# A change to a kernel

A Trainium2 kernel in Tile for eight cores. Each change is traced through the code before it is run; then its result is given, and at the end why.

## The inputs

From the reference program:

~~~python
kernel_name = 'mk_seq_postln_d1_jaxref_r8_0adee2'
~~~

The reference program's inputs, by name, type and shape, before any split over the cores:

~~~text
L0_attn_x: bfloat16 [4, 1024, 128]
L0_attn_Wq: bfloat16 [128, 128]
L0_attn_Wk: bfloat16 [128, 128]
L0_attn_Wv: bfloat16 [128, 128]
L0_attn_Wo: bfloat16 [128, 128]
L0_attn_Wg1: bfloat16 [128, 8]
L0_attn_Wg2: bfloat16 [8, 128]
L0_attn_ln_w: bfloat16 [128]
L0_attn_ln_b: bfloat16 [128]
L0_ffn_gate_w: bfloat16 [128, 8]
L0_ffn_Wg: bfloat16 [8, 128, 352]
L0_ffn_Wu: bfloat16 [8, 128, 352]
L0_ffn_Wd: bfloat16 [8, 352, 128]
L0_ffn_Sg: bfloat16 [128, 176]
L0_ffn_Su: bfloat16 [128, 176]
L0_ffn_Sd: bfloat16 [176, 128]
~~~

## The kernel

This version passes the check below.

~~~python
import numpy as np
import ml_dtypes
import concourse.bass as bass
import concourse.tile as tile
from concourse import mybir
from concourse.libnrt import (
    PhysicalAddress,
    get_dma_mask_from_physical,
    logical_to_physical_core_id,
)
BF = mybir.dt.bfloat16
FH = mybir.dt.float16
F32 = mybir.dt.float32
U32 = mybir.dt.uint32
ACT = mybir.ActivationFunctionType
ALU = mybir.AluOpType
EPS = 1e-5
NE = 8
NI = 352
NG = 2
TG = 256
NCH = 2
SC = 64.0
def input_shard_spec():
    return {"L0_attn_x": (("core_a", "core_b"), None, None)}
def _rope_tables():
    d = 8
    inv = 1.0 / 10000.0 ** (np.arange(0, d, 2, dtype=np.float32) / np.float32(d))
    pos = np.arange(1024, dtype=np.float32)
    ang = (pos[:, None] * inv[None, :].astype(np.float32)).astype(np.float32)
    cos = np.concatenate([np.cos(ang), np.cos(ang)], axis=-1)
    sin = np.concatenate([-np.sin(ang), np.sin(ang)], axis=-1)
    t = np.stack([cos, sin], axis=0).reshape(2, 2, 4, 128, 8) / 8.0
    own = t.transpose(1, 3, 0, 2, 4)
    pre = np.stack([np.zeros_like(own[0]), own[0]])
    t = np.stack([pre, own], axis=2).reshape(256, 128)
    return np.ascontiguousarray(t).astype(np.float16)
def _consts():
    ident = np.eye(128, dtype=np.float32)
    m = np.arange(128) % 64
    causal = (np.arange(64)[None, :] >= m[:, None]).astype(np.float32)
    p = np.arange(128)
    bd = (p[:, None] // 8 == p[None, :] // 8).astype(np.float32)
    cen = ident - 1.0 / 128
    return np.concatenate([ident, causal, bd, cen], axis=1).astype(np.float16)
def _identb():
    return np.eye(128, dtype=np.float32).astype(ml_dtypes.bfloat16)
def _consts32():
    p = np.arange(128)
    maskj = (((p[:, None] % 32) // 8) == np.arange(4)[None, :]).astype(np.float32)
    half = np.stack([(p < 64) * 0.5, (p >= 64) * 0.5], axis=1).astype(np.float32)
    iota8 = np.tile(np.arange(8, dtype=np.float32)[None, :], (128, 1))
    return np.concatenate([maskj, half, iota8], axis=1).astype(np.float32)
class _Ordered:
    def __init__(self, tc, engine):
        self._tc, self._engine = tc, engine
    def __getattr__(self, name):
        f = getattr(self._engine, name)
        if not callable(f):
            return f
        def call(*args, **kw):
            r = f(*args, **kw)
            if isinstance(r, bass.BassInstruction):
                self._tc.keep_in_program_order(r)
            return r
        return call
class _OrderedCore:
    def __init__(self, tc):
        self._nc = tc.nc
        for e in ("tensor", "vector", "scalar", "gpsimd"):
            setattr(self, e, _Ordered(tc, getattr(tc.nc, e)))
    def __getattr__(self, name):
        return getattr(self._nc, name)
def kernel(tc, ins, outs):
    nc = _OrderedCore(tc)
    out = outs[0]
    x = ins["L0_attn_x"]
    Wq, Wk, Wv, Wo = (ins["L0_attn_" + n] for n in ("Wq", "Wk", "Wv", "Wo"))
    Wg1, Wg2 = ins["L0_attn_Wg1"], ins["L0_attn_Wg2"]
    ln_w, ln_b = ins["L0_attn_ln_w"], ins["L0_attn_ln_b"]
    gate_w = ins["L0_ffn_gate_w"]
    Wg, Wu, Wd = ins["L0_ffn_Wg"], ins["L0_ffn_Wu"], ins["L0_ffn_Wd"]
    Sg, Su, Sd = ins["L0_ffn_Sg"], ins["L0_ffn_Su"], ins["L0_ffn_Sd"]
    rope_d = nc.inline_tensor(_rope_tables(), name="rope_tab")
    const_d = nc.inline_tensor(_consts(), name="const_tab")
    identb_d = nc.inline_tensor(_identb(), name="identb_tab")
    const32_d = nc.inline_tensor(_consts32(), name="const32_tab")
    with (
        tc.sbuf_pool(name="w", bufs=1) as wp,
        tc.sbuf_pool(name="a", bufs=2) as ap,
        tc.sbuf_pool(name="h", bufs=4) as hp,
        tc.psum_pool(name="px", bufs=4) as px,
        tc.psum_pool(name="py", bufs=3) as py,
        tc.psum_pool(name="pd", bufs=1) as pd,
        tc.tile_pool(name="dr", bufs=1, space=bass.MemoryType.DRAM) as dr,
    ):
        pp_ = [px, py]
        cb_d = dr.tile([16, 128], FH, name="cb_d")
        x_all = wp.tile([128, 2, 4, 128], BF, name="x_all")
        rope = wp.tile([128, 2, 2, 4, 8], FH, name="rope")
        cst = wp.tile([128, 448], FH, name="cst")
        identb = wp.tile([128, 128], BF, name="identb")
        cst32 = wp.tile([128, 14], F32, name="cst32")
        wall = wp.tile([128, 384], BF, name="wall")
        w12 = wp.tile([128, 128], FH, name="w12")
        wo_sb = wp.tile([128, 128], BF, name="wo_sb")
        wg1_sb = wp.tile([128, 8], BF, name="wg1_sb")
        wg2_sb = wp.tile([8, 128], BF, name="wg2_sb")
        lnw_sb = wp.tile([128, 1], BF, name="lnw_sb")
        lnb_sb = wp.tile([128, 1], BF, name="lnb_sb")
        gw_sb = wp.tile([128, 8], BF, name="gw_sb")
        wg_sb = wp.tile([128, 24 * 128], BF, name="wg_sb")
        wu_sb = wp.tile([128, 24 * 128], BF, name="wu_sb")
        wd_sb = wp.tile([128, 24, 128], BF, name="wd_sb")
        recv = [wp.tile([64 if g else 128, 8, 256], BF, name=f"recv{g}") for g in range(3)]
        fz = wp.tile([128, 256], BF, name="fz")
        nc.vector.memset(fz[:], 0.0)
        warm = wp.tile([128, 1], F32, name="warm")
        nc.vector.memset(warm[:], 0.0)
        nfill = [0]
        def fill(n):
            nfill[0] += 1
            ft = pd.tile([128, 512], F32, name=f"fill{nfill[0]}", tag="d")
            for _ in range(n):
                nc.tensor.matmul(ft[:, 0:256], lhsT=fz[:, 0:128], rhs=fz[:, 0:256], start=True, stop=True)
        nc.vector.memset(recv[0][:], 0.0)
        nc.sync.dma_start(
            out=x_all[:], in_=x[0].rearrange("(h p c) e -> p h c e", h=2, c=4)
        )
        nc.scalar.dma_start(out=identb[:], in_=identb_d[:, :])
        nc.scalar.activation(warm[:], warm[:], ACT.Silu)
        nc.gpsimd.dma_start(out=wall[:, 0:128], in_=Wq[:, :])
        nc.sync.dma_start(out=wall[:, 128:256], in_=Wk[:, :])
        ppe = nc.tensor.partition_id()
        hpe = ppe % 2
        pid = nc.sync.partition_id()
        nc.scalar.dma_start(out=wall[:, 256:384], in_=Wv[:, :])
        nc.scalar.dma_start(out=cst[:], in_=const_d[:, :])
        nc.gpsimd.dma_start(out=wo_sb[:], in_=Wo[:, :])
        nc.sync.dma_start(
            out=rope[:].rearrange("p a b c e -> p (a b c e)"),
            in_=rope_d[bass.ds((pid % 2) * 128, 128), :],
        )
        nc.gpsimd.dma_start(out=lnw_sb[:], in_=ln_w[:].rearrange("(p o) -> p o", o=1))
        nc.sync.dma_start(out=cst32[:], in_=const32_d[:, :])
        nc.gpsimd.dma_start(out=wg1_sb[:], in_=Wg1[:, :])
        nc.sync.dma_start(out=wg2_sb[:], in_=Wg2[:, :])
        nc.sync.dma_start(out=lnb_sb[:], in_=ln_b[:].rearrange("(p o) -> p o", o=1))
        nc.sync.dma_start(out=gw_sb[:], in_=gate_w[:, :])
        nc.vector.memset(wg_sb[:, 176:256], 0.0)
        nc.vector.memset(wu_sb[:, 176:256], 0.0)
        nc.vector.memset(wd_sb[:, 1, :], 0.0)
        for j in (1, 2):
            nc.vector.memset(recv[j][:], 0.0)
        nc.sync.dma_start(out=wg_sb[:, 0:176], in_=Sg[:, :])
        nc.sync.dma_start(out=wu_sb[:, 0:176], in_=Su[:, :])
        nc.sync.dma_start(out=wd_sb[:, 0, :], in_=Sd[0:128, :])
        nc.sync.dma_start(out=wd_sb[0:48, 1, :], in_=Sd[128:176, :])
        wdf = Wd[:, :, :].rearrange("e i h -> (e i) h")
        for hlf in range(2):
            es = slice(4 * hlf, 4 * hlf + 4)
            cs = slice(256 + 1408 * hlf, 256 + 1408 * hlf + 1408)
            nc.sync.dma_start(
                out=wg_sb[:, cs].rearrange("p (e i) -> p e i", e=4),
                in_=Wg[es, :, :].rearrange("e p i -> p e i"),
            )
            nc.sync.dma_start(
                out=wu_sb[:, cs].rearrange("p (e i) -> p e i", e=4),
                in_=Wu[es, :, :].rearrange("e p i -> p e i"),
            )
            nc.sync.dma_start(
                out=wd_sb[:, 2 + 11 * hlf : 13 + 11 * hlf, :],
                in_=wdf[1408 * hlf : 1408 * hlf + 1408, :].rearrange("(k p) h -> p k h", p=128),
            )
        ident = cst[:, 0:128]
        causal = cst[:, 128:192]
        bdm = cst[:, 192:320]
        cen = cst[:, 320:448]
        maskj = cst32[:, 0:4]
        half5 = cst32[:, 4:6]
        iota8 = cst32[:, 6:14]
        eps3 = wp.tile([128, 1], F32, name="eps3")
        nc.gpsimd.memset(eps3[:], EPS)
        nhalf = wp.tile([128, 4], F32, name="nhalf")
        nc.gpsimd.memset(nhalf[:], -0.5)
        r1 = [wp.tile([128, NCH, 132], F32, name=f"r1{g}") for g in range(NG)]
        for g in range(NG):
            nc.gpsimd.memset(r1[g][:, :, 128:129], float(np.sqrt(128 * EPS)))
        lnw32 = wp.tile([128, 1], F32, name="lnw32")
        w1f = wp.tile([128, 128], F32, name="w1f")
        cen32 = wp.tile([128, 128], F32, name="cen32")
        nc.gpsimd.tensor_copy(lnw32[:], lnw_sb[:])
        nc.gpsimd.tensor_scalar(
            out=w1f[:], in0=wo_sb[:], scalar1=lnw32[:, 0:1], scalar2=None, op0=ALU.mult
        )
        nc.gpsimd.tensor_copy(cen32[:], cen)
        xflat = x_all[:].rearrange("p h c e -> p (h c e)")
        xTg = [wp.tile([128, TG], BF, name=f"xT{g}") for g in range(NG)]
        xpT = wp.tile([128, 512], BF, name="xpT")
        fill(6)
        x_ps = px.tile([128, 4, 128], BF, name="x_ps", tag="mm")
        for c in range(4):
            nc.tensor.transpose(x_ps[:, c, :], xflat[:, bass.ds(hpe * 512 + c * 128, 128)], identb[:])
        for g in range(NG):
            nc.vector.tensor_copy(
                xTg[g][:].rearrange("e (p c) -> e p c", c=4),
                x_ps[:, :, g * 64 : (g + 1) * 64].rearrange("e c p -> e p c"),
            )
        def prefix_x():
            xp_ps = py.tile([128, 4, 128], BF, name="xp_ps", tag="mm")
            for c in range(4):
                nc.tensor.transpose(xp_ps[:, c, :], x_all[:, 0, c, :], identb[:])
            nc.scalar.copy(
                xpT[:].rearrange("e (p c) -> e p c", c=4), xp_ps[:].rearrange("e c p -> e p c")
            )
        qk = [wp.tile([128, NCH, 2, 128], FH, name=f"qk{g}") for g in range(NG)]
        v2 = [wp.tile([128, NCH, 2, 128], FH, name=f"v2{g}") for g in range(NG)]
        gt = [wp.tile([128, NCH, 128], FH, name=f"gt{g}") for g in range(NG)]
        qkr = [wp.tile([128, NCH, 2, 128], FH, name=f"qkr{g}") for g in range(NG)]
        def proj(g):
            for c in range(NCH):
                if c:
                    yield
                pj = pp_[g].tile([128, 384], F32, name=f"pj{g}{c}", tag="mm")
                o = c * 128
                nc.tensor.matmul(pj[:], lhsT=xTg[g][:, o : o + 128], rhs=wall[:], start=True, stop=True)
                nc.scalar.activation(
                    qk[g][:, c].rearrange("p a e -> p (a e)"), pj[:, 0:256], ACT.Silu
                )
                pjs[g].append(pj)
        pjs = [[], []]
        def v2_act(g, cs):
            for c in cs:
                for c2 in range(2):
                    nc.scalar.activation(
                        v2[g][:, c, c2, :], pjs[g][c][:, 256:384], ACT.Copy, scale=half5[:, c2 : c2 + 1]
                    )
        def v2_dve(g):
            for c in range(NCH):
                if c:
                    yield
                nc.vector.tensor_tensor(
                    out=v2[g][:, c],
                    in0=pjs[g][c][:, 256:384].unsqueeze(1).broadcast_to([128, 2, 128]),
                    in1=half5.unsqueeze(2).broadcast_to([128, 2, 128]),
                    op=ALU.mult,
                )
        def rope_apply(eng, eng2, dst, src, which, cs, rep, nm, mid=False, eng0=None):
            nch = cs.stop - cs.start
            cosb = rope[:, which, 0, cs, :].unsqueeze(2).broadcast_to([128, nch, rep, 8])
            sinv = rope[:, which, 1, cs, :]
            ta = wp.tile([128, nch, rep, 8], FH, name="ta" + nm)
            tb = wp.tile([128, nch, rep, 8], FH, name="tb" + nm)
            s3 = src.rearrange("p c (h d) -> p c h d", d=8)
            (eng0 or eng).tensor_tensor(out=ta[:], in0=s3, in1=cosb, op=ALU.mult)
            for hh in range(2):
                if hh == 1 and mid:
                    yield
                eng.tensor_tensor(
                    out=tb[:, :, :, 4 * hh : 4 * hh + 4],
                    in0=s3[:, :, :, 4 - 4 * hh : 8 - 4 * hh],
                    in1=sinv[:, :, 4 * hh : 4 * hh + 4].unsqueeze(2).broadcast_to([128, nch, rep, 4]),
                    op=ALU.mult,
                )
            if eng2 is not eng:
                yield
            eng2.tensor_tensor(
                out=dst.rearrange("p c (h d) -> p c h d", d=8), in0=ta[:], in1=tb[:], op=ALU.add
            )
        kp = [wp.tile([128, 2, 128], FH, name=f"kp{hf}") for hf in range(2)]
        vp = wp.tile([128, 4, 128], FH, name="vp")
        kpr = [wp.tile([128, 2, 128], FH, name=f"kpr{hf}") for hf in range(2)]
        def prefix_proj():
            for hf in range(2):
                if hf:
                    yield
                pp = py.tile([128, 2, 256], F32, name=f"pp{hf}", tag="mm")
                cs = slice(2 * hf, 2 * hf + 2)
                for c in range(2):
                    o = (2 * hf + c) * 128
                    nc.tensor.matmul(
                        pp[:, c, :], lhsT=xpT[:, o : o + 128], rhs=wall[:, 128:384], start=True, stop=True
                    )
                nc.scalar.activation(kp[hf][:], pp[:, :, 0:128], ACT.Silu)
                pps.append(pp)
        pps = []
        def prefix_v():
            for hf in range(2):
                if hf:
                    yield
                nc.scalar.activation(
                    vp[:, 2 * hf : 2 * hf + 2, :], pps[hf][:, :, 128:256], ACT.Copy, scale=0.5
                )
        aT = wp.tile([128, 128], F32, name="aT")
        w2 = wp.tile([128, 128], FH, name="w2")
        xb = [wp.tile([128, NCH, 128], F32, name=f"xb{g}") for g in range(NG)]
        bcol = wp.tile([128, 128], FH, name="bcol")
        def prep_w12():
            w1t_ps = pd.tile([8, 128], BF, name="w1t_ps", tag="d")
            nc.tensor.transpose(w1t_ps[:], wg1_sb[:], identb[:])
            w1t = wp.tile([8, 128], BF, name="w1t")
            nc.scalar.copy(w1t[:], w1t_ps[:])
            yield
            w12_ps = pd.tile([128, 128], F32, name="w12_ps", tag="d")
            nc.tensor.matmul(w12_ps[:], lhsT=w1t[:], rhs=wg2_sb[:], start=True, stop=True)
            nc.scalar.copy(w12[:], w12_ps[:])
        def gates(g):
            g_ps = px.tile([128, NCH, 128], F32, name=f"g_ps{g}", tag="mm")
            for c in range(NCH):
                o = c * 128
                nc.tensor.matmul(
                    g_ps[:, c, :], lhsT=xTg[g][:, o : o + 128], rhs=w12[:], start=True, stop=True
                )
            nc.scalar.activation(gt[g][:], g_ps[:], ACT.Tanh, scale=0.5)
        def prep_wo():
            aT_ps = pd.tile([128, 128], F32, name="aT_ps", tag="d")
            nc.tensor.matmul(aT_ps[:], lhsT=w1f[:], rhs=cen32[:], start=True, stop=True)
            nc.scalar.copy(aT[:], aT_ps[:])
            yield
            b_ps = pd.tile([128, 1], F32, name="b_ps", tag="d")
            nc.tensor.matmul(b_ps[:], lhsT=wo_sb[:], rhs=lnb_sb[:], start=True, stop=True)
            nc.scalar.copy(bcol[:], b_ps[:, 0:1].broadcast_to([128, 128]))
        def prep_wo2():
            w2_ps = pd.tile([128, 128], F32, name="w2_ps", tag="d")
            nc.tensor.matmul(w2_ps[:], lhsT=aT[:], rhs=cen32[:], start=True, stop=True)
            nc.scalar.activation(w2[:], w2_ps[:], ACT.Copy, scale=SC)
        def prep_xb(g):
            xb_ps = py.tile([128, NCH, 128], F32, name=f"xb_ps{g}", tag="mm")
            for c in range(NCH):
                nc.tensor.matmul(
                    xb_ps[:, c, :], lhsT=xTg[g][:, c * 128 : (c + 1) * 128], rhs=cen,
                    start=(c == 0), stop=False,
                )
                nc.tensor.matmul(
                    xb_ps[:, c, :], lhsT=bcol[:], rhs=cen, start=False, stop=(c == NCH - 1)
                )
            nc.scalar.copy(xb[g][:], xb_ps[:])
        x2T = [wp.tile([128, TG], FH, name=f"x2T{g}") for g in range(NG)]
        cw = [wp.tile([128, 8, NCH], FH, name=f"cw{g}") for g in range(NG)]
        xc = [wp.tile([128, 4 if g else 8, TG], FH, name=f"xc{g}") for g in range(NG)]
        xh = [wp.tile([128, 4, 128], FH, name=f"xh{hv}") for hv in range(2)]
        s_sbs, s_bds = {}, {}
        def states(g):
            s_ps = px.tile([128, 4, 32], F32, name=f"s_ps{g}", tag="mm")
            terms = [(kpr[c // 2][:, c % 2], vp[:, c], 4) for c in range(4)]
            for gg in range(g):
                terms += [(qkr[gg][:, c, 1], v2[gg][:, c, c2], 4) for c in range(NCH) for c2 in range(2)]
            terms += [(qkr[g][:, i // 2, 1], v2[g][:, i // 2, i % 2], 3 - i) for i in range(3)]
            for i, (kk, vv, n) in enumerate(terms):
                if i == len(terms) - 3 and g:
                    yield
                for r in range(4):
                    rows = slice(32 * r, 32 * r + 32)
                    nc.tensor.matmul(
                        s_ps[rows, 4 - n :, :],
                        lhsT=kk[:, rows],
                        rhs=vv[:, rows].unsqueeze(1).broadcast_to([128, n, 32]),
                        start=(i == 0),
                        stop=(i == len(terms) - 1),
                    )
            s_sb = ap.tile([128, 4, 32], FH, name=f"s_sb{g}", tag="s_sb")
            nc.scalar.copy(s_sb[:], s_ps[:])
            s_sbs[g] = s_sb
        def masked_states(g):
            s_sb = s_sbs[g]
            s_bd = ap.tile([128, 4, 4, 32], FH, name=f"s_bd{g}", tag="s_bd")
            nc.vector.tensor_tensor(
                out=s_bd[:],
                in0=s_sb[:].unsqueeze(2).broadcast_to([128, 4, 4, 32]),
                in1=bdm.rearrange("p (r e) -> p r e", r=4).unsqueeze(1).broadcast_to([128, 4, 4, 32]),
                op=ALU.mult,
            )
            s_bds[g] = s_bd
        def attn_a(g):
            yield from rope_apply(
                nc.vector,
                nc.vector,
                qkr[g][:].rearrange("p c a e -> p c (a e)"),
                qk[g][:].rearrange("p c a e -> p c (a e)"),
                1,
                slice(2 * g, 2 * g + 2),
                32,
                f"o{g}",
                mid=(g == 1),
            )
            yield
            tq_ps = pp_[g].tile([128, NCH, 128], FH, name=f"tq_ps{g}", tag="mm")
            tk_ps = py.tile([128, NCH, 128], FH, name=f"tk_ps{g}", tag="mm")
            qT = ap.tile([128, TG], FH, name=f"qT{g}", tag="qT")
            kT = ap.tile([128, TG], FH, name=f"kT{g}", tag="kT")
            qbd = ap.tile([128, 4, TG], FH, name=f"qbd{g}", tag="qbd")
            for a, t_ps in ((0, tq_ps), (1, tk_ps)):
                for c in range(NCH):
                    nc.tensor.transpose(t_ps[:, c, :], qkr[g][:, c, a, :], ident)
            if g:
                nc.vector.tensor_copy(kT[:], tk_ps[:].rearrange("p c n -> p (c n)"))
            else:
                nc.scalar.copy(kT[:], tk_ps[:].rearrange("p c n -> p (c n)"))
            yield
            if g:
                nc.scalar.copy(qT[:], tq_ps[:].rearrange("p c n -> p (c n)"))
            for j in range(4):
                nc.vector.tensor_scalar(
                    out=qbd[:, j, :], in0=qT[:] if g else tq_ps[:].rearrange("p c n -> p (c n)"),
                    scalar1=maskj[:, j : j + 1], scalar2=None, op0=ALU.mult,
                )
            yield
            if g == 0:
                nc.scalar.copy(qT[:], tq_ps[:].rearrange("p c n -> p (c n)"))
                yield
            em = [ap.tile([128, NCH, 4, 64], FH, name=f"em{g}{r}", tag=f"em{r}") for r in range(4)]
            def energy(r):
                rows = slice(32 * r, 32 * r + 32)
                e_ps = pp_[g].tile([128, NCH, 4, 64], F32, name=f"e_ps{g}{r}", tag="mm")
                for c in range(NCH):
                    for c2 in range(2):
                        o = c * 128 + c2 * 64
                        nc.tensor.matmul(
                            e_ps[64 * c2 : 64 * c2 + 64, c, :, :],
                            lhsT=kT[rows, o : o + 64],
                            rhs=qbd[rows, :, o : o + 64],
                            start=True,
                            stop=True,
                        )
                cb = causal.unsqueeze(1).broadcast_to([128, 8, 64])
                src = e_ps[:].rearrange("p c j n -> p (c j) n")
                eng = nc.vector
                if g == 1 and r == 0:
                    et = ap.tile([128, 8, 64], FH, name=f"et{g}{r}", tag="et")
                    nc.scalar.copy(et[:], src)
                    src = et[:]
                    eng = nc.gpsimd
                eng.tensor_tensor(
                    out=em[r][:].rearrange("p c j n -> p (c j) n"), in0=src, in1=cb, op=ALU.mult
                )
            for r in (0, 1, 2) if g == 0 else (1, 2, 3, 0):
                energy(r)
                yield
            og = ap.tile([128, NCH, 128], FH, name=f"og{g}", tag="og")
            o_ps = pp_[g].tile([128, NCH, 128], F32, name=f"o_ps{g}", tag="mm")
            order = (0, 1, 2, 3) if g == 0 else (1, 2, 3, 0)
            for r in order:
                for h in range(4 * r, 4 * r + 4):
                    for c in range(NCH):
                        for c2 in range(2):
                            nc.tensor.matmul(
                                o_ps[64 * c2 : 64 * c2 + 64, c, 8 * h : 8 * h + 8],
                                lhsT=em[r][:, c, h % 4, :],
                                rhs=v2[g][:, c, c2, 8 * h : 8 * h + 8],
                                start=(h == 4 * order[0] and c == 0),
                                stop=False,
                            )
                yield
                if g == 0 and r == 0:
                    energy(3)
                    yield
            for c in range(NCH):
                for c2 in range(2):
                    o = c * 128 + c2 * 64
                    nc.tensor.matmul(
                        o_ps[64 * c2 : 64 * c2 + 64, c, :],
                        lhsT=qT[:, o : o + 64],
                        rhs=s_bds[g][:, 2 * c + c2].rearrange("p r e -> p (r e)"),
                        start=False,
                        stop=(c == NCH - 1),
                    )
            yield
            nc.vector.scalar_tensor_tensor(
                out=og[:], in0=gt[g][:], scalar=1.0, in1=o_ps[:], op0=ALU.add, op1=ALU.mult
            )
            ogT_ps = pp_[g].tile([128, NCH, 128], FH, name=f"ogT_ps{g}", tag="mm")
            for c in range(NCH):
                nc.tensor.transpose(ogT_ps[:, c, :], og[:, c, :], ident)
            ogT = ap.tile([128, TG], FH, name=f"ogT{g}", tag="ogT")
            nc.scalar.copy(ogT[:], ogT_ps[:].rearrange("p c n -> p (c n)"))
            rs1 = ln_rs(lambda c: og[:, c, :], f"a{g}", SC * SC)[1]
            yield
            y_ps = pp_[g].tile([128, NCH, 128], F32, name=f"y_ps{g}", tag="mm")
            for c in range(NCH):
                nc.tensor.matmul(
                    y_ps[:, c, :], lhsT=ogT[:, c * 128 : (c + 1) * 128], rhs=w2[:], start=True, stop=True
                )
            yield
            ss = ap.tile([128, NCH], F32, name=f"ss{g}", tag="ss")
            sq = ap.tile([128, NCH, 132], BF, name=f"sq{g}", tag="sq")
            rs2 = ap.tile([128, NCH], F32, name=f"rs2{g}", tag="rs2")
            for c in range(NCH):
                nc.vector.scalar_tensor_tensor(
                    out=r1[g][:, c, 0:128],
                    in0=y_ps[:, c, :],
                    scalar=rs1[:, c : c + 1],
                    in1=xb[g][:, c, :],
                    op0=ALU.mult,
                    op1=ALU.add,
                )
                nc.scalar.activation(
                    sq[:, c, 0:129], r1[g][:, c, 0:129], ACT.Square,
                    scale=float(1.0 / np.sqrt(128.0)), accum_out=ss[:, c : c + 1],
                )
            nc.gpsimd.tensor_tensor(out=rs2[:], in0=ss[:], in1=nhalf[:, 0:NCH], op=ALU.pow)
            yield
            x2 = ap.tile([128, NCH, 128], FH, name=f"x2{g}", tag="x2")
            x2T_ps = pp_[g].tile([128, NCH, 128], FH, name=f"x2T_ps{g}", tag="mm")
            for c in range(NCH):
                nc.scalar.activation(x2[:, c, :], r1[g][:, c, 0:128], ACT.Copy, scale=rs2[:, c : c + 1])
                if g == 0:
                    nc.tensor.transpose(x2T_ps[:, c, :], x2[:, c, :], ident)
            yield
            if g:
                for c in range(NCH):
                    nc.tensor.transpose(x2T_ps[:, c, :], x2[:, c, :], ident)
            if g == 0:
                nc.scalar.copy(
                    x2T[g][:].rearrange("f (ch p) -> f ch p", ch=2),
                    x2T_ps[:].rearrange("f c (n ch) -> f ch (c n)", ch=2),
                )
            else:
                nc.scalar.copy(
                    x2T[g][:].rearrange("f (c ch n) -> f c ch n", c=2, ch=2),
                    x2T_ps[:].rearrange("f c (n ch) -> f c ch n", ch=2),
                )
            yield
            l_ps = pp_[g].tile([128, NCH, 8], F32, name=f"l_ps{g}", tag="mm")
            for c in range(NCH):
                nc.tensor.matmul(
                    l_ps[:, c, :], lhsT=x2T[g][:, c * 128 : (c + 1) * 128], rhs=gw_sb[:], start=True, stop=True
                )
            attn_state[g] = l_ps
        attn_state = {}
        def attn_b(g, xoff):
            l_ps = attn_state[g]
            lg = ap.tile([128, NCH, 8], F32, name=f"lg{g}", tag="lg")
            nc.vector.tensor_copy(lg[:], l_ps[:])
            mx = ap.tile([128, NCH, 8], F32, name=f"mx{g}", tag="mx")
            ix = ap.tile([128, NCH, 8], U32, name=f"ix{g}", tag="ix")
            for c in range(NCH):
                nc.vector.max(out=mx[:, c, :], in_=lg[:, c, :])
            dl = ap.tile([128, NCH], F32, name=f"dl{g}", tag="dl")
            nc.vector.tensor_tensor(out=dl[:], in0=mx[:, :, 0], in1=mx[:, :, 1], op=ALU.subtract)
            th = ap.tile([128, NCH], F32, name=f"th{g}", tag="th")
            nc.scalar.activation(th[:], dl[:], ACT.Tanh, scale=0.5)
            for c in range(NCH):
                nc.vector.max_index(out=ix[:, c, :], in_max=mx[:, c, :], in_values=lg[:, c, :])
            yield
            ixf = ap.tile([128, NCH, 2], F32, name=f"ixf{g}", tag="ixf")
            nc.vector.tensor_copy(ixf[:], ix[:, :, 0:2])
            eq = ap.tile([128, NCH, 2, 8], F32, name=f"eq{g}", tag="eq")
            nc.vector.tensor_tensor(
                out=eq[:],
                in0=ixf[:].unsqueeze(3).broadcast_to([128, NCH, 2, 8]),
                in1=iota8.unsqueeze(1).unsqueeze(1).broadcast_to([128, NCH, 2, 8]),
                op=ALU.is_equal,
            )
            ea = ap.tile([128, NCH, 8], F32, name=f"ea{g}", tag="ea")
            eb = ap.tile([128, NCH, 8], F32, name=f"eb{g}", tag="eb")
            nc.gpsimd.tensor_tensor(out=ea[:], in0=eq[:, :, 0, :], in1=eq[:, :, 1, :], op=ALU.add)
            nc.gpsimd.tensor_tensor(out=eb[:], in0=eq[:, :, 0, :], in1=eq[:, :, 1, :], op=ALU.subtract)
            ec = ap.tile([128, NCH, 8], F32, name=f"ec{g}", tag="ec")
            nc.gpsimd.tensor_tensor(
                out=ec[:], in0=eb[:], in1=th[:].unsqueeze(2).broadcast_to([128, NCH, 8]), op=ALU.mult
            )
            nc.gpsimd.tensor_tensor(
                out=cw[g][:].rearrange("p e c -> p c e"), in0=ec[:], in1=ea[:], op=ALU.add
            )
            yield
            def xc_pe(ep):
                cb_ps = (py if g or ep > 1 else px).tile([128, 2, TG], F32, name=f"cb{g}{ep}", tag="mm")
                for k in range(2):
                    for c in range(NCH):
                        nc.tensor.matmul(
                            cb_ps[:, k, c * 128 : (c + 1) * 128],
                            lhsT=cw[g][:, 2 * ep + k, c : c + 1].broadcast_to([128, 128]),
                            rhs=ident,
                            start=True,
                            stop=True,
                        )
                xo = xc[g][:, 2 * ep : 2 * ep + 2, :]
                x2b = x2T[g][:].unsqueeze(1).broadcast_to([128, 2, TG])
                if ep in xoff:
                    cbs = ap.tile([128, 2, TG], FH, name=f"cbs{g}{ep}", tag="cbs")
                    nc.scalar.activation(cbs[:], cb_ps[:], ACT.Copy, scale=0.5)
                    nc.gpsimd.tensor_tensor(out=xo, in0=cbs[:], in1=x2b, op=ALU.mult)
                else:
                    nc.vector.scalar_tensor_tensor(
                        out=xo, in0=cb_ps[:], scalar=0.5, in1=x2b, op0=ALU.mult, op1=ALU.mult
                    )
            if g:
                cT_ps = py.tile([16, 128], FH, name="cT_ps", tag="mm")
                nc.tensor.transpose(cT_ps[:], cw[g][:].rearrange("p e c -> p (e c)"), ident)
                cT = ap.tile([16, 128], FH, name="cT", tag="cT")
                nc.scalar.activation(cT[:], cT_ps[:], ACT.Copy, scale=0.5)
                nc.sync.dma_start(out=cb_d[:], in_=cT[:])
                cbs = wp.tile([128, 4, TG], FH, name="cbs1")
                nc.sync.dma_start(
                    out=cbs[:].rearrange("p e t -> p (e t)"),
                    in_=cb_d[8:, :].rearrange("r t -> (r t)").unsqueeze(0).broadcast_to([128, 4 * TG]),
                )
                yield
                for ep in range(2):
                    xc_pe(ep)
                    yield
                for hv in range(2):
                    cols = slice(128 * hv, 128 * hv + 128)
                    (nc.gpsimd if hv else nc.vector).tensor_tensor(
                        out=xh[hv][:],
                        in0=cbs[:, :, cols],
                        in1=x2T[g][:, cols].unsqueeze(1).broadcast_to([128, 4, 128]),
                        op=ALU.mult,
                    )
                    yield
                return
            for ep in range(4):
                xc_pe(ep)
                yield
        def ln_rs(src, nm, vscale):
            st = ap.tile([128, NCH, 6], F32, name="st" + nm, tag="st")
            mv = ap.tile([128, NCH, 2], F32, name="mv" + nm, tag="mv")
            rs = ap.tile([128, NCH], F32, name="rs" + nm, tag="rs")
            for c in range(NCH):
                nc.vector.bn_stats(st[:, c, :], src(c))
            for c in range(NCH):
                nc.vector.bn_aggr(mv[:, c, :], st[:, c, :])
            ve = ap.tile([128, NCH], F32, name="ve" + nm, tag="ve")
            nc.vector.tensor_scalar(
                out=ve[:], in0=mv[:, :, 1], scalar1=float(vscale), scalar2=EPS, op0=ALU.mult, op1=ALU.add
            )
            nc.gpsimd.tensor_tensor(out=rs[:], in0=ve[:], in1=nhalf[:, 0:NCH], op=ALU.pow)
            return mv, rs
        res = [wp.tile([128, NCH, 128], BF, name=f"res{g}") for g in range(NG)]
        def mpool(g, pi):
            return py if pi % 3 == 2 and (g or pi > 3) else px
        sgs = [[], []]
        def moe_g(g):
            for pi in range(12):
                gp = mpool(g, pi).tile([128, 2, TG], F32, name=f"gp{g}{pi}", tag="mm")
                for k in range(2):
                    i = 2 * pi + k
                    nc.tensor.matmul(
                        gp[:, k, :], lhsT=wg_sb[:, i * 128 : (i + 1) * 128], rhs=x2T[g][:], start=True, stop=True
                    )
                sg = hp.tile([128, 2, TG], BF, name=f"sg{g}{pi}", tag=f"sg{g}")
                nc.scalar.activation(sg[:], gp[:], ACT.Silu)
                sgs[g].append(sg)
                yield
        def moe(g, mg):
            d_ps = None
            pend = []
            def down():
                nonlocal d_ps
                i0, ht = pend.pop(0)
                if i0 == 0:
                    if g:
                        d_ps = py.tile([128, NCH, 128], F32, name=f"d{g}", tag="mm")
                    else:
                        d_ps = pd.tile([128, NCH, 128], F32, name=f"d{g}", tag="d")
                    for c in range(NCH):
                        nc.tensor.matmul(
                            d_ps[:, c, :], lhsT=x2T[g][:, c * 128 : (c + 1) * 128], rhs=ident,
                            start=(c == 0), stop=False,
                        )
                for k in range(2):
                    for c in range(NCH):
                        nc.tensor.matmul(
                            d_ps[:, c, :],
                            lhsT=ht[:, k, c * 128 : (c + 1) * 128],
                            rhs=wd_sb[:, i0 + k, :],
                            start=False,
                            stop=(i0 + k == 23 and c == NCH - 1),
                        )
            def back(pi, up, sg):
                ht = hp.tile([128, 2, TG], BF, name=f"ht{g}{pi}", tag=f"ht{g}")
                nc.vector.tensor_tensor(out=ht[:], in0=up[:], in1=sg[:], op=ALU.mult)
                pend.append((2 * pi, ht))
                if len(pend) > 1:
                    down()
            last = []
            for pi in range(12):
                if len(sgs[g]) <= pi:
                    step(mg)
                up = mpool(g, pi).tile([128, 2, TG], F32, name=f"up{g}{pi}", tag="mm")
                for k in range(2):
                    i = 2 * pi + k
                    wu_i = wu_sb[:, i * 128 : (i + 1) * 128]
                    if i < 2:
                        nc.tensor.matmul(up[:, k, :], lhsT=wu_i, rhs=x2T[g][:], start=True, stop=True)
                        continue
                    e0 = (i - 2) * 128 // NI
                    e1 = ((i - 1) * 128 - 1) // NI
                    b = e1 * NI - (i - 2) * 128 if e0 != e1 else 0
                    nc.tensor.matmul(up[:, k, :], lhsT=wu_i, rhs=xc[g][:, e1, :], start=True, stop=True)
                    if b:
                        nc.tensor.matmul(
                            up[0:b, k, :], lhsT=wu_i[:, 0:b], rhs=xc[g][:, e0, :], start=True, stop=True
                        )
                last.append((pi, up, sgs[g][pi]))
                if len(last) > (2 if g else 1):
                    back(*last.pop(0))
                yield
            while last:
                back(*last.pop(0))
            while pend:
                down()
            yield
            if g == 0:
                junk = ap.tile([128, NCH, 128], BF, name="junk", tag="junk")
                sm = wp.tile([128, NCH], F32, name="sm")
                sq3 = wp.tile([128, NCH], F32, name="sq3")
                for c in range(NCH):
                    nc.scalar.activation(
                        junk[:, c, :], d_ps[:, c, :], ACT.Copy, scale=1.0 / 128, accum_out=sm[:, c : c + 1]
                    )
                    nc.scalar.activation(
                        junk[:, c, :], d_ps[:, c, :], ACT.Square,
                        scale=float(1.0 / np.sqrt(128.0)), accum_out=sq3[:, c : c + 1],
                    )
                m2 = wp.tile([128, NCH], F32, name="m2")
                rs3 = wp.tile([128, NCH], F32, name="rs3")
                nm3 = wp.tile([128, NCH], F32, name="nm3")
                nc.gpsimd.tensor_tensor(out=m2[:], in0=sm[:], in1=sm[:], op=ALU.mult)
                nc.gpsimd.tensor_tensor(out=sq3[:], in0=sq3[:], in1=m2[:], op=ALU.subtract)
                nc.gpsimd.tensor_scalar(
                    out=sq3[:], in0=sq3[:], scalar1=0.0, scalar2=EPS, op0=ALU.max, op1=ALU.add
                )
                nc.gpsimd.tensor_tensor(out=rs3[:], in0=sq3[:], in1=nhalf[:, 0:NCH], op=ALU.pow)
                nc.gpsimd.tensor_scalar(
                    out=nm3[:], in0=sm[:], scalar1=-1.0, scalar2=None, op0=ALU.mult
                )
                nc.gpsimd.tensor_tensor(out=nm3[:], in0=nm3[:], in1=rs3[:], op=ALU.mult)
                yield
                for c in range(NCH):
                    nc.scalar.activation(
                        res[g][:, c, :], d_ps[:, c, :], ACT.Identity, bias=nm3[:, c : c + 1],
                        scale=rs3[:, c : c + 1],
                    )
                return
        sgh = [[], []]
        resh = [wp.tile([128, 128], BF, name=f"resh{hv}") for hv in range(2)]
        def hpool(hv, qi):
            return py if (6 * hv + qi) % 3 == 2 else px
        def moe_gh(hv):
            cols = slice(128 * hv, 128 * hv + 128)
            for qi in range(6):
                gp = hpool(hv, qi).tile([128, 4, 128], F32, name=f"gh{hv}{qi}", tag="mm")
                for k in range(4):
                    i = 4 * qi + k
                    nc.tensor.matmul(
                        gp[:, k, :], lhsT=wg_sb[:, i * 128 : (i + 1) * 128], rhs=x2T[1][:, cols],
                        start=True, stop=True,
                    )
                sg = hp.tile([128, 4, 128], BF, name=f"sgh{hv}{qi}", tag="sg1")
                nc.scalar.activation(sg[:], gp[:], ACT.Silu)
                sgh[hv].append(sg)
                yield
        def moe_h(hv, mg):
            cols = slice(128 * hv, 128 * hv + 128)
            def xce(e):
                return xc[1][:, e, cols] if e < 4 else xh[hv][:, e - 4, :]
            dt = []
            def down(qi, ht):
                if qi == 0:
                    if hv:
                        dt.append(pd.tile([128, 128], F32, name=f"dh{hv}", tag="d"))
                    else:
                        dt.append(py.tile([128, 128], F32, name=f"dh{hv}", tag="mm"))
                    nc.tensor.matmul(dt[0][:], lhsT=x2T[1][:, cols], rhs=ident, start=True, stop=False)
                for k in range(4):
                    i = 4 * qi + k
                    nc.tensor.matmul(
                        dt[0][:], lhsT=ht[k], rhs=wd_sb[:, i, :], start=False, stop=(i == 23)
                    )
            last, pend = [], []
            def back():
                qi, up = last.pop(0)
                ht = hp.tile([128, 4, 128], BF, name=f"hth{hv}{qi}", tag="ht1")
                if hv and qi == 5:
                    ht2 = hp.tile([128, 2, 128], BF, name="hth15b", tag="ht15b")
                    nc.vector.tensor_tensor(
                        out=ht[:, 0:2, :], in0=up[:, 0:2, :], in1=sgh[hv][qi][:, 0:2, :], op=ALU.mult
                    )
                    nc.vector.tensor_tensor(
                        out=ht2[:], in0=up[:, 2:4, :], in1=sgh[hv][qi][:, 2:4, :], op=ALU.mult
                    )
                    parts = [ht[:, 0, :], ht[:, 1, :], ht2[:, 0, :], ht2[:, 1, :]]
                else:
                    nc.vector.tensor_tensor(out=ht[:], in0=up[:], in1=sgh[hv][qi][:], op=ALU.mult)
                    parts = [ht[:, k, :] for k in range(4)]
                pend.append((qi, parts))
                if len(pend) > 1:
                    down(*pend.pop(0))
            for qi in range(6):
                if len(sgh[hv]) <= qi:
                    step(mg)
                up = hpool(hv, qi).tile([128, 4, 128], F32, name=f"uh{hv}{qi}", tag="mm")
                for k in range(4):
                    i = 4 * qi + k
                    wu_i = wu_sb[:, i * 128 : (i + 1) * 128]
                    if i < 2:
                        nc.tensor.matmul(up[:, k, :], lhsT=wu_i, rhs=x2T[1][:, cols], start=True, stop=True)
                        continue
                    e0 = (i - 2) * 128 // NI
                    e1 = ((i - 1) * 128 - 1) // NI
                    b = e1 * NI - (i - 2) * 128 if e0 != e1 else 0
                    nc.tensor.matmul(up[:, k, :], lhsT=wu_i, rhs=xce(e1), start=True, stop=True)
                    if b:
                        nc.tensor.matmul(up[0:b, k, :], lhsT=wu_i[:, 0:b], rhs=xce(e0), start=True, stop=True)
                last.append((qi, up))
                if len(last) > (1 if hv else 2):
                    back()
                yield
            while last:
                back()
                yield
            down(*pend.pop(0))
            yield
            d_ps = dt[0]
            st3 = wp.tile([128, 6], F32, name=f"st3{hv}")
            mv3 = wp.tile([128, 2], F32, name=f"mv3{hv}")
            rs3 = wp.tile([128, 1], F32, name=f"rs3{hv}")
            sd3 = wp.tile([128, 1], F32, name=f"sd3{hv}")
            if hv:
                nc.scalar.activation(warm[:], warm[:], ACT.Sqrt)
            nc.vector.bn_stats(st3[:], d_ps[:])
            nc.vector.bn_aggr(mv3[:], st3[:])
            if hv:
                nc.scalar.activation(sd3[:], mv3[:, 1:2], ACT.Sqrt, bias=eps3[:, 0:1])
                nc.vector.reciprocal(rs3[:], sd3[:])
            else:
                nc.gpsimd.tensor_scalar(
                    out=sd3[:], in0=mv3[:, 1:2], scalar1=EPS, scalar2=None, op0=ALU.add
                )
                nc.gpsimd.tensor_tensor(out=rs3[:], in0=sd3[:], in1=nhalf[:, 0:1], op=ALU.pow)
            yield
            nc.vector.tensor_scalar(
                out=resh[hv][:], in0=d_ps[:], scalar1=mv3[:, 0:1], scalar2=rs3[:, 0:1],
                op0=ALU.subtract, op1=ALU.mult,
            )
        out_f = out[:, :, :].rearrange("b n e -> (b n) e")
        o0 = out_f.rearrange("(r g p c) e -> g p r (c e)", r=8, g=NG, c=NCH)[0]
        oh = out_f.rearrange("(r g h q c) e -> g h q r (c e)", r=8, g=NG, h=2, c=2)[1]
        def send(cc, j):
            if j == 0:
                o, parts = o0, [(res[0][:].rearrange("p c e -> p (c e)"), slice(0, 256))]
            else:
                o = oh[j - 1]
                parts = [(resh[j - 1][64 * c : 64 * c + 64, :], slice(128 * c, 128 * c + 128)) for c in range(2)]
            for src, cs in parts:
                nc.sync.dma_start(out=o[:, 0, cs], in_=src)
            for arm in tc.SwitchCoreId([mybir.EngineType.Pool], n=128):
                rank = arm.logical % 8
                base = logical_to_physical_core_id(arm.logical - rank)
                tgt = PhysicalAddress.from_phys(base)
                if rank:
                    for src, cs in parts:
                        cc.remote_dma(
                            recv[j][:, rank, cs],
                            src,
                            remote_sem=cc.sems[j],
                            pid=tgt.pnc,
                            routing_id=tgt.rid,
                            dma_engine_mask=get_dma_mask_from_physical(arm.pa.phys, base),
                        )
                else:
                    if j == 0:
                        cc.wait_entry_barrier(synchronizes=[recv[0][:]])
                    tot = 0
                    for r in range(1, 8):
                        src_r = logical_to_physical_core_id(arm.logical + r)
                        tot += len(parts) * get_dma_mask_from_physical(src_r, base).bit_count()
                    cc.wait_inc(cc.sems[j], tot, acquire=[recv[j][:]])
            nc.sync.dma_start(out=o[:, 1:8, :], in_=recv[j][:, 1:8, :])
        def drain(gen):
            for _ in gen:
                pass
        def step(gen, n=1):
            for _ in range(n):
                if next(gen, "end") == "end":
                    return False
            return True
        a0, a1 = attn_a(0), attn_a(1)
        b0, b1 = attn_b(0, (1, 2, 3)), attn_b(1, (0, 1))
        j1, w12g, pfx, pfv, wog = proj(1), prep_w12(), prefix_proj(), prefix_v(), prep_wo()
        fill(2)
        drain(proj(0))
        prefix_x()
        step(w12g)
        fx = px.tile([128, 512], F32, name="fx", tag="mm")
        def fillx(n):
            for _ in range(n):
                nc.tensor.matmul(fx[:, 0:256], lhsT=fz[:, 0:128], rhs=fz[:, 0:256], start=True, stop=True)
        fillx(3)
        step(pfx)
        step(wog)
        fillx(1)
        v2g = v2_dve(0)
        step(a0)
        step(v2g)
        step(a0)
        step(pfx)
        step(pfv)
        drain(rope_apply(nc.gpsimd, nc.gpsimd, kpr[0][:], kp[0][:], 0, slice(0, 2), 16, "p0"))
        step(a0)
        step(w12g)
        fillx(3)
        step(a0)
        step(pfv)
        drain(v2g)
        drain(
            rope_apply(nc.gpsimd, nc.gpsimd, kpr[1][:], kp[1][:], 0, slice(2, 4), 16, "p1", eng0=nc.vector)
        )
        step(a0)
        fill(2)
        step(a0)
        step(a0)
        gates(0)
        drain(wog)
        step(a0)
        step(a0)
        drain(states(0))
        step(a0)
        step(a0)
        masked_states(0)
        step(a0)
        step(a0)
        prep_wo2()
        step(j1)
        step(a0)
        prep_xb(0)
        step(j1)
        step(a0)
        step(v2_dve(1))
        v2_act(1, (1,))
        s1 = states(1)
        step(s1)
        step(a0)
        step(a1)
        gates(1)
        prep_xb(1)
        step(a1)
        fill(4)
        step(a1)
        step(a0)
        step(a1)
        step(a0)
        drain(s1)
        fill(3)
        drain(a0)
        with tc.collective(
            replica_groups=[list(range(8))], shared_outs=[r[:] for r in recv], sems=3
        ) as cc:
            g0 = moe_g(0)
            m0 = moe(0, g0)
            ga, gb = moe_gh(0), moe_gh(1)
            ma, mb = moe_h(0, ga), moe_h(1, gb)
            step(b0)
            step(m0)
            step(b0)
            step(a1)
            step(g0)
            fill(2)
            step(a1)
            step(a1)
            step(g0)
            masked_states(1)
            step(a1)
            step(g0)
            fill(2)
            step(a1)
            step(b0)
            step(b0)
            step(b0)
            step(a1)
            step(a1)
            step(a1)
            step(a1)
            step(g0)
            step(m0)
            step(a1)
            step(m0)
            step(a1)
            step(a1)
            step(g0)
            step(m0)
            step(a1)
            step(m0)
            step(m0)
            step(a1)
            step(g0)
            step(b0)
            step(m0)
            drain(a1)
            step(g0)
            step(m0)
            step(b1)
            step(b1)
            step(m0)
            step(m0)
            step(b1)
            step(b1)
            step(m0)
            step(b1)
            step(ga)
            step(m0)
            step(ma)
            step(ga)
            step(ma)
            step(ga)
            step(m0)
            step(ma)
            step(ga)
            step(b1)
            step(m0)
            step(b1)
            step(ma)
            step(ga)
            drain(b1)
            step(ma)
            step(ga)
            drain(m0)
            step(ma)
            step(gb)
            send(cc, 0)
            step(ma)
            step(mb)
            step(gb)
            step(ma)
            step(mb)
            step(gb)
            step(ma)
            step(mb)
            step(gb)
            step(mb)
            step(gb)
            step(gb)
            step(ma)
            step(mb)
            drain(ma)
            step(mb)
            send(cc, 1)
            drain(mb)
            send(cc, 2)
~~~

## The check

Each version is built for the chip and then run in the instruction-level simulator with its race detector on. The run must end, and the outputs must be finite and agree with the reference within bounds. A version can fail by a data race, a semaphore race, a deadlock, NaN or inf, wrong values, a read of memory that it has not written, or a refusal by the build. The simulator fills memory that was never written with NaN and refuses most reads of bytes that still belong to an earlier tile. Tile gives a tile its slot at its first write; tiles of one tag take their slots in the order in which the code first writes them, while other ready work may be reordered; a deadlock over slots is found when the kernel is built.

## Change 1, to the kernel above

~~~diff
--- before.py
+++ after.py
@@ -963,32 +963,31 @@
             masked_states(1)
             step(a1)
             step(g0)
-            fill(2)
+            step(m0)
+            step(a1)
+            step(a1)
             step(a1)
             step(b0)
             step(b0)
+            step(a1)
+            step(a1)
             step(b0)
-            step(a1)
-            step(a1)
-            step(a1)
-            step(a1)
             step(g0)
-            step(m0)
-            step(a1)
-            step(m0)
-            step(a1)
+            step(a1)
+            step(b0)
+            step(m0)
             step(a1)
             step(g0)
             step(m0)
             step(a1)
-            step(m0)
-            step(m0)
-            step(a1)
+            step(a1)
+            step(m0)
             step(g0)
-            step(b0)
-            step(m0)
+            step(m0)
+            step(a1)
+            step(m0)
+            step(g0)
             drain(a1)
-            step(g0)
             step(m0)
             step(b1)
             step(b1)
~~~

### Trace

1. Hunk inventory. All edits sit in the step list inside the `tc.collective` block.
   - `fill(2)` after the third explicit `step(g0)` goes. It wrote a pd tile of tag "d" and read `fz`.
   - In its place come `step(m0)`, `step(a1)`, `step(a1)`. These touch `up01` in px, `wu_sb`, `xc[0]`, `sgs[0]`, and `o_ps1` in py.
   - Two `step(a1)` move in front of the third collective-block `step(b0)` of that stretch, and the fourth `step(b0)` of the stretch moves earlier.
   - The later `m0`, `g0`, `a1` steps are re-interleaved. The last `step(g0)` moves before `drain(a1)`.
   - No shape, tag, semaphore or operand text changes.

2. State of a1. Before the block it is stepped four times: rope mid, rope end, tq/tk with kT, then qT/qbd. In the block, steps 5 to 8 run `energy(1)`, `energy(2)`, `energy(3)`, `energy(0)`. The eighth is the `step(a1)` after `masked_states(1)`. The new order then runs steps 9, 10, 11 (o_ps for r = 1, 2, 3), 12 (r = 0) and 13 (`s_bds[1]` matmuls). Does 13 have `s_bds[1]`? `masked_states(1)` sits above it, and `drain(s1)` ran before the block, so yes.

3. State of b0. It is not stepped before the block. Its first step ends at the yield after `max_index`. Its second ends after `cw[0]` is written. Its third runs `for ep in range(4): xc_pe(ep)` with ep = 0, which is the first write of `xc[0][:, 0:2, :]`. The fourth writes experts 2 and 3, the fifth 4 and 5, the sixth 6 and 7. The block opens `step(b0)`, `step(m0)`, `step(b0)`, so b0 stands at its second yield, with `cw[0]` done and `xc[0]` untouched.

4. State of m0. Its first step is pi = 0: `len(sgs[0]) <= 0` pulls one g0 step, then `up00` takes i = 0 and 1, which pass `if i < 2` and read `x2T[0]`. It yields. Three explicit `step(g0)` follow, so `sgs[0]` holds 4 entries.

5. The added `step(m0)` is therefore pi = 1. `len(sgs[0]) <= 1` is false. The loop takes i = 2 and 3. For i = 2, `e0 = 0 // 352 = 0`, `e1 = 127 // 352 = 0`, b = 0. The line executed is `nc.tensor.matmul(up[:, k, :], lhsT=wu_i, rhs=xc[g][:, e1, :], ...)`, reading `xc[0][:, 0, :]`. For i = 3, e0 = 128 // 352 = 0 and e1 = 255 // 352 = 0, the same bytes.

6. Is there an earlier writer of `xc[0]`? It is declared `wp.tile([128, 4 if g else 8, TG], ...)` with no memset. The memsets cover `fz`, `warm`, `recv`, pads of `wg_sb`/`wu_sb`/`wd_sb`, `eps3`, `nhalf`, and a column of `r1`. Within xc_pe both branches, `scalar_tensor_tensor(out=xo...)` and the GpSimd multiply, are the only writers. Both are traced by b0, and the third `step(b0)` now comes after the added `step(m0)` and three `step(a1)`.

7. Could scheduling repair it? Dependencies follow the order in which the code traces accesses, so the later xc_pe write is a write-after-read that waits for the matmul. `keep_in_program_order` also holds the TensorE order: the `cb00` broadcast matmuls that feed xc_pe(0) are traced after the pi = 1 up matmuls. The read precedes the data on every schedule. In the old list the next m0 step came after three b0 steps, with experts 0 to 5 written.

8. Remaining places, briefly. After the added m0, two b0 steps give experts 0 to 3, then a third gives 4 and 5, and the fourth gives 6 and 7 before the next `step(m0)` (pi = 2, i = 4, 5: e0 = 0, e1 = 0 for i = 4 since 383 // 352 = 1 gives e1 = 1 with b = 96). Correction: e1 is 1 for i = 4, still among written experts. Every later m0 step finds all eight experts written. `drain(a1)` still precedes the first `step(b1)`, which reads `attn_state[1]`.

9. PSUM slots: `up01` takes a px slot, while a1 uses py. `back(0)` in the same m0 step consumes `up00` and `sgs[0][0]`, both written, so no cycle shows there. The removed `fill(2)` carries no reader.

10. Weighing. One fault is certain on every schedule: the pi = 1 up matmul reads `xc[0][:, 0, :]` before any write of that tile. The bytes are unwritten, NaN-filled, and the tile has no slot through a first write yet. The unwritten read comes before any NaN could reach an output, so it ranks above E. The forecast is a failure by a read of never-written memory.

Verdict before the run: it reads memory that it has not written, or goes out of bounds (chance of passing: 3 in 100).

### Result

The version read memory that it had not written, or went out of bounds.

~~~text
concourse.bass_interp.WorkerFailure: Worker process crashed during simulation: 1 (exit code 1), 2 (exit code 1), 3 (exit code 1), 4 (exit code 1), 5 (exit code 1), 6 (exit code 1), 7 (exit code 1), 8 (exit code 1)
Worker 1 raised RuntimeError: Attempt to read data for sbuf tensor xc0_226 (id: 59) accessed memory that's uninitialized
(The other workers' errors are in this exception's `raised`, and on stderr.)
~~~

## Trying a fix

Steps 5 and 6 of the trace found this fault: the message's `xc0_226` is `xc[0]`, read by the matmuls of `up01` in the added `step(m0)`. A repair must trace the write of expert 0 first; moving that `step(m0)` behind one `step(b0)` supplies it and keeps all other reordered steps.

~~~diff
--- before.py
+++ after.py
@@ -964,9 +964,9 @@
             step(a1)
             step(g0)
-            step(m0)
             step(a1)
             step(a1)
             step(a1)
             step(b0)
+            step(m0)
             step(b0)
             step(a1)
~~~

The third `step(b0)` writes experts 0 and 1 before pi = 1 reads expert 0. All eight are written before pi = 2. `back(0)` is still traced before the `step(g0)` that writes `sg04`, so four `sg0` slots suffice. `up01` and `cb01` fit in px, and no `fill` follows the first write of `d0`. The remaining risk is a wait cycle among the reordered a1 and m0 tiles in py, where the count stays within three. Chance of passing: 93 in 100.

The patched version passed the check.

The run confirms that one `step(b0)` traced ahead of the added `step(m0)` is enough and that the order builds; it was not run on a chip. It does not prove the slot counts tile by tile. The patch cures the fault. It gives up the place where `fill(2)` stood: the `up01` matmuls no longer precede the three `step(a1)`. Moving a `step(b0)` in front of that `step(m0)` would also mend it, untested.

## Why change 1 failed

Tile orders accesses as the code traces them, so a write traced after a read waits for the read and can never supply it. This rule comes from the Tile model. In the kernel before the change, the third to fifth `step(b0)` stood ahead of the second `step(m0)` and protected the read.

A chip would be harmed (not run): the matmul would multiply whatever SBUF held, and `up01` feeds `ht`, `d_ps` and the output.

The trace in hindsight. The forecast was right. Step 5 decided it, fixing pi = 1's operand as `xc[0][:, 0, :]`; step 6 excluded other writers.

Step 8 has a false count: "(pi = 2, i = 4, 5: e0 = 0, e1 = 0". For i = 4, e1 = 383 // 352 = 1 with b = 96, as its own correction says; for i = 5, e0 = 384 // 352 = 1 and e1 = 511 // 352 = 1, which stayed uncorrected. All experts are written by then, so nothing follows from it.

The message names an SBUF tensor that the simulator could address, and the build did not refuse. The result settles that this order builds and that the read is reported as uninitialized. The patched version settles that the change's other reordered steps pass the check.

To carry over. When generator steps are re-interleaved, count each generator's yields and check that the step writing a tile is traced before the consumer step that reads it, since Tile orders accesses by trace order and will not move a later write ahead of an earlier read.
